# A change to a kernel

A Trainium2 kernel in raw Bass. Each change is traced through the code before it is run; then its result is given, and at the end why.

## The inputs

From the reference program:

~~~python
kernel_name = 'mk_adaln_ffn_d2_seqx_r4_0ea196'
~~~

The reference program's inputs, by name, type and shape:

~~~text
x: float32 [8, 512, 256]
itok_B_0_8: int32 [8]
itok_B_0_7: int32 [8]
L0_cond_W1: float32 [10, 256, 64]
L0_cond_b1: float32 [10, 64]
L0_cond_W2: float32 [10, 64, 256]
L0_cond_b2: float32 [10, 256]
L0_cond_gamma: float32 [10, 256]
L0_cond_beta: float32 [10, 256]
L0_ffn_W1: float32 [1024, 256]
L0_ffn_b1: float32 [1024]
L0_ffn_W2: float32 [256, 1024]
L0_ffn_b2: float32 [256]
L1_cond_weight: float32 [8, 256, 256]
L1_cond_bias: float32 [8, 256]
L1_ffn_w1: float32 [1024, 256]
L1_ffn_conv_w: float32 [1024, 1, 3]
L1_ffn_conv_b: float32 [1024]
L1_ffn_w2: float32 [256, 1024]
~~~

## The kernel

This version passes the check below. Parts that the changes do not touch are left out, as marked.

~~~python
from contextlib import ExitStack
import numpy as np
import concourse.bass as bass
from concourse import mybir
ALU = mybir.AluOpType
ACT = mybir.ActivationFunctionType
AX_X = mybir.AxisListType.X
F32 = mybir.dt.float32
F16 = mybir.dt.float16
BF16 = mybir.dt.bfloat16
I32 = mybir.dt.int32
U16 = mybir.dt.uint16
P = 128
OFFSET = 1536.0
ROUND = float(3 << 22) + 0x6600
QMAX = 127.0
INTEGER = float(3 << 22)
CODE = 128.0
UNIT = 2.0 ** -24
QEPS = 1e-5
LN_EPS = 1e-5
def build_program(nc, t):
    B, S, D = t["x"].shape
    H = t["w1a"].shape[1]
    A = t["cw1"].shape[2]
    L = t["cw1"].shape[0]
    NS = t["cwl1"].shape[0]
    KD = D // P
    KH = H // P
    TB = S // P
    PAIRS = B * TB // 2
    NW = float(H * D)
    assert TB == 4 and KD == 2 and KH == 8 and S == 512 and A == 64 and B % 2 == 0
    with ExitStack() as ctx:
        def sb(name, shape, dt=F32):
            return ctx.enter_context(nc.sbuf_tensor(name, shape, dt))
        def sem(name):
            return ctx.enter_context(nc.semaphore(name))
        def sems(name, n):
            return [sem(f"{name}{k}") for k in range(n)]
        def wait(eng, s, n):
            if isinstance(n, int) and n <= 0:
                return
            eng.wait_ge(s, n)
        psum = ctx.enter_context(nc.psum_tensor("banks", [P, 8, 512], F32))
        def bank(k, n=1):
            return psum[:, k, :] if n == 1 else psum[:, k:k + n, :]
        def bank16(k, dt):
            return psum[:, k, :].bitcast(dt)
        id32 = sb("id32", [P, P])
        id16 = sb("id16", [P, P], F16)
        idb = sb("idb", [P, P], BF16)
        ones = sb("ones", [P, P])
# ... lines 54 to 61 left out
        wsum = sb("wsum", [P, 4])
        tiny = sb("tiny", [P, 1])
        ws = sb("ws", [P, 4])
# ... lines 65 to 71 left out
        w_up0 = tern[0][:, :].rearrange("p (k h) -> p k h", k=KD)
        w_dn0 = tern[1][:, :].rearrange("p (k d) -> p k d", k=KH)
        w_up1 = tern[2][:, :].rearrange("p (k h) -> p k h", k=KD)
        w_dn1 = tern[3][:, :].rearrange("p (k d) -> p k d", k=KH)
        x2T = sb("x2T", [P, TB, KD, P])
        xT = [sb("xT", [P, KD, S]), x2T[:, :, :, :].rearrange("p a k c -> p (a k c)").rearrange("p (k s) -> p k s", k=KD)]
# ... lines 78 to 85 stand in the diff
        xx = [sb("xx", [P, 2, D]), dqb[0][:, :].rearrange("p (a d) -> p a d", a=2)]
        sums = [sb(f"sums{k}", [P, 2]) for k in range(2)]
        nmean = [sb(f"nmean{k}", [P, 2]) for k in range(2)]
        ssq = [sb(f"ssq{k}", [P, 2]) for k in range(2)]
        squares_out = [sb(f"squares{k}", [P, D], BF16)[:, :] for k in range(4)]
        vare = [sb(f"vare{k}", [P, 2]) for k in range(2)]
        rstd = [sb(f"rstd{k}", [P, 2]) for k in range(2)]
        zg = sb("zg", [P, 2, D])
# ... lines 94 to 108 left out
        r1 = [sb(f"r1_{k}", [P, H], U16) for k in range(TB)]
        q1T = [sb(f"q1T{k}", [P, KH, P], BF16) for k in range(TB)]
        b1row, b1rest = g1[1], g1[0]
# ... lines 112 to 119 stand in the diff
        s_ones = sem("s_ones")
        s_hone = sem("s_hone")
        s_raw = sems("s_raw", 4)
        s_wsum = sem("s_wsum")
        s_wtot = sem("s_wtot")
        s_wsc = sem("s_wsc")
        s_low = sem("s_low")
        s_tern = sems("s_tern", 4)
# ... lines 128 to 130 left out
        s_ldid = sem("s_ldid")
        s_ldb2 = sem("s_ldb2")
        s_ids = sem("s_ids")
        s_ldT = sems("s_ldT", 2)
# ... lines 135 to 141 stand in the diff
        s_xx = sem("s_xx")
        s_nmean = sems("s_nmean", PAIR)
        s_ssq = sem("s_ssq")
        s_vare = sem("s_vare")
        s_rstd = sem("s_rstd")
        s_zg = sem("s_zg")
        s_z = sem("s_z")
# ... lines 149 to 153 left out
        s_split = sems("s_split", 3)
        s_qc = sem("s_qc")
        s_zT = sem("s_zT")
        s_qT = sem("s_qT")
# ... lines 158 to 164 left out
        s_r1 = sems("s_r1", TB)
        s_q1T = sems("s_q1T", TB)
# ... lines 167 to 193 left out
        s2 = [sb(f"s2_{k}", [P, 1]) for k in range(2)]
        qs2 = [sb(f"qs2_{k}", [P, 1]) for k in range(2)]
        dq2 = [sb(f"dq2_{k}", [P, 1]) for k in range(TB)]
# ... lines 197 to 205 stand in the diff
        s_tabz = sem("s_tabz")
        s_ldtab = sem("s_ldtab")
        s_subj = sem("s_subj")
        s_table = sem("s_table")
        p_dq2 = sem("p_dq2")
        p_xT = sems("p_xT", 2)
        p_xTe = sems("p_xTe", 2)
        p_lin = sems("p_lin", 2)
        p_y = sems("p_y", 2)
# ... lines 215 to 218 left out
        p_ry = sems("p_ry", 2)
        p_yT = sem("p_yT")
        p_yTe = sem("p_yTe")
        p_bc = sem("p_bc")
        p_bce = sem("p_bce")
# ... lines 224 to 231 left out
        p_cT = sems("p_cT", TB)
        p_silu = sems("p_silu", TB)
        p_am2 = sem("p_am2")
        p_s2 = sem("p_s2")
        p_qs2 = sems("p_qs2", TB)
        p_r2 = sems("p_r2", TB)
        p_q2T = sems("p_q2T", TB)
        p_dn = sems("p_dn", TB)
        p_o = sems("p_o", TB)
        p_st = sems("p_st", 2)
        def item(ap, n):
            return ap[bass.ds(n, 1)].squeeze(0)
        def on(op, b, *k):
            if 0 <= b < B:
                op(b, *k)
        def later(op, b):
            if b > 0:
                on(op, b)
# ... lines 250 to 254 left out
        def pair(b, p):
            return PAIR * b + p + 1
# ... lines 257 to 267 left out
        xT_tiles = t["xT"].rearrange("(k p) (b s) -> b p k s", p=P, b=B)
# ... lines 269 to 273 left out
        def _(sp):
            sp.dma_start(ids_sb[:, 0:B], t["ids0"]).then_inc(s_ids, 16)
            def language(b):
                return sp.value_load(ids_sb[0:1, bass.ds(b, 1)], min_val=0, max_val=L - 1)
            def load_adapter_weights(b):
                par = b % 2
                wait(sp, s_hmm, b - 1)
                wait(sp, s_relu, b - 1)
                lang = language(b)
                sp.dma_start(cw1[par][:, :, :], item(cw1_all, lang)).then_inc(s_ldT[par], 16)
                sp.dma_start(cb1[par][:, :], item(t["cb1"], lang)).then_inc(s_ldcb[par], 16)
            def load_second(b):
                par = b % 2
                lang = language(b)
# ... lines 288 to 302 stand in the diff
                    .then_inc(s_raw[n], 16)
            def transpose1(b, j):
                sp.wait_ge(s_r1[j], b + 1)
                wait(sp, s_dn, tile(b - 1, j))
                sp.dma_start_transpose(q1T[j][:, :, :].bitcast(U16), r1[j][:, :]).then_inc(s_q1T[j], 16)
            def slot1(s):
                on(transpose1, s - 4, 0)
                later(load_adapter_weights, s)
# ... lines 311 to 317 stand in the diff
            def load2(b):
                par = b % 2
                if b == 0:
                    sp.wait_ge(s_ids, 32)
                subj = sp.value_load(ids_sb[0:1, bass.ds(b + B, 1)], min_val=0, max_val=NS - 1)
                wait(sp, p_lin[1], b - 1)
                sp.dma_start(wl1[par][:, :, :], item(wl_all, subj)).then_inc(p_ldw[par], 16)
            def transpose2(b, k):
                sp.wait_ge(p_r2[k], b + 1)
                if b == 0 and k < 2:
                    sp.wait_ge(s_dn, tile(B - 1, k))
                if k >= 2:
                    sp.wait_ge(p_dn[k - 2], b + 1)
                else:
                    wait(sp, p_dn[k + 2], b)
                sp.dma_start_transpose(q2T[k % 2][:, :, :], r2[k % 2][:, :]).then_inc(p_q2T[k], 16)
            def store2(b, k):
                sp.wait_ge(p_o[k], b + 1)
                sp.dma_start(out_tiles[b, k], tokens(b)[:, k, :]).then_inc(p_st[k % 2], 16)
# ... lines 337 to 346 left out
            def load_ids():
                sp.dma_start(ids_sb[:, B:2 * B], t["ids1"]).then_inc(s_ids, 16)
            def load_table():
                sp.wait_ge(s_tabz, 1)
                for r in (32, 64, 96):
                    sp.dma_start(table32[r:r + NS, :], t["bl1"]).then_inc(s_ldtab, 16)
            def load_taps():
                sp.dma_start(taps[:, :, :], t["taps"].rearrange("(k p) j -> p k j", p=P)).then_inc(s_const, 16)
                sp.dma_start(convb[:, :], t["convb"]).then_inc(s_const, 16)
            def load_first_rows():
                sp.dma_start(xT[0][:, :, :], xT_tiles[0]).then_inc(s_ldT[0], 16)
                sp.wait_ge(s_ids, 16)
# ... lines 359 to 370 stand in the diff
                transpose1(6, 1); transpose1(6, 2); transpose1(6, 3); load2(2); transpose1(7, 0)
                transpose1(7, 1); transpose1(7, 2); load2(3); transpose1(7, 3); transpose2(0, 0)
            run(opening, slot1, closing, slot2)
            sp.wait_ge(p_st[0], 32 * B)
            sp.wait_ge(p_st[1], 32 * B)
        @block.scalar
        def _(act):
            act.dma_start(raw[0].rearrange("p (k h) -> p k h", k=KD),
                          t["w1a"].rearrange("(k p) h -> p k h", p=P)).then_inc(s_raw[0], 16)
            act.dma_start(id32[:, :], t["ident"]).then_inc(s_ldid, 16)
# ... lines 381 to 385 left out
            act.dma_start(b2f[:, :], t["b2a"].to_broadcast([P, D])).then_inc(s_ldb2, 16)
            act.wait_ge(s_ones, 1)
            act.activation(tiny[:, :], ones[:, 0:1], ACT.Gelu)
            def scaled_weights(n):
                act.wait_ge(s_wsc, 2 * n + 2)
                act.activation(raw[n], raw[n], ACT.Copy, scale=iws[:, n:n + 1], bias=INTEGER).then_inc(s_wround, 1)
            def ternary(n):
                act.wait_ge(s_wclip, n)
                act.activation(tern[n][:, :], raw[n], ACT.Copy, bias=-INTEGER).then_inc(s_tern[n], 1)
            def identities():
                act.wait_ge(s_ldid, 16)
                act.activation(id16[:, :], id32[:, :], ACT.Copy)
                act.activation(idb[:, :], id32[:, :], ACT.Copy).then_inc(s_ident, 1)
            def weight_sum(n):
                act.wait_ge(s_raw[n], 16)
                wait(act, s_wsum, n)
                act.activation(junk, raw[n], ACT.Abs, accum_out=wsum[:, n:n + 1]).then_inc(s_wsum, 1)
            def bias_leading():
                act.wait_ge(s_wsc, 2)
                act.wait_ge(s_ldb1, 48)
                act.activation(bias9b[:, :], b1row[:, :], ACT.Copy, scale=iws[:, 0:1]).then_inc(s_b1, 1)
                act.wait_ge(s_b1, 1)
                act.activation(b1row[:, :], b1row[:, :], ACT.Copy, scale=iws[:, 0:1]).then_inc(s_b1, 1)
            def bias_middle():
                act.wait_ge(s_b1, 3)
                act.activation(bias9b[64:P, :], b1rest[64:P, :], ACT.Copy).then_inc(s_b1, 1)
            def load_rows(b):
                par = b % 2
                wait(act, s_hmm, b - 1)
                act.dma_start(xT[par][:, :, :], xT_tiles[b]).then_inc(s_ldT[par], 16)
            def load_tokens(b):
                par = b % 2
                wait(act, s_xx, pair(b - 2, 1))
                act.dma_start(tokens(b), x_tiles[b]).then_inc(s_ldx[par], 16)
            def adapter_hidden(b):
# ... lines 421 to 428 stand in the diff
                for k in range(2):
                    ins = act.activation(squares_out[2 * p + k], xx[p][:, k, :], ACT.Square, bias=nmean[p][:, k:k + 1],
                                         accum_out=ssq[p][:, k:k + 1])
                ins.then_inc(s_ssq, 1)
            def round_z(b, p):
                act.wait_ge(s_qsz, pair(b, p))
                wait(act, s_zT, pair(b, p - 1))
                for k in range(2):
                    ins = act.activation(rz[:, k, :], z[p][:, k, :], ACT.Copy, scale=qsz[p][:, k:k + 1], bias=ROUND)
                ins.then_inc(s_rz, 1)
            def untranspose_z(b, p):
# ... lines 440 to 443 left out
                act.activation(qcT[p][:, :, :].rearrange("p a c -> p (a c)"),
                               bank16(BANK_QT, BF16)[:, 512:768], ACT.Copy).then_inc(s_qT, 1)
# ... lines 446 to 452 left out
            def round1(b, j):
                act.wait_ge(s_qs1, tile(b, j))
                wait(act, s_q1T[j], 16 * b)
                act.activation(r1[j][:, :], g1[j % 2][:, :], ACT.Copy, scale=qs1[j % 2][:, 0:1],
                               bias=CODE).then_inc(s_r1[j], 1)
# ... lines 458 to 472 left out
            def lead(b, k):
                act.wait_ge(p_xT[k], b + 1)
                wait(act, p_lin[k], b)
                act.activation(x2T[:, 2 * k:2 * k + 2, :, :].rearrange("p a k c -> p (a k c)"),
                               bank(bank_x(b)), ACT.Copy).then_inc(p_xTe[k], 1)
            def evacuate(b, k):
                act.wait_ge(p_lin[k], b + 1)
                wait(act, p_ry[k], b)
                act.activation(y[:, 2 * k:2 * k + 2, :], bank(bank_y(b)).rearrange("p (a d) -> p a d", a=2),
                               ACT.Copy).then_inc(p_y[k], 1)
            def lead_q(b):
                act.wait_ge(p_yT, b + 1)
                wait(act, p_up, KH * (b - 1))
                act.activation(yT[b % 2][:, :, :], bank16(bank_y(b), F16).rearrange("p (k s) -> p k s", k=KD),
                               ACT.Copy, bias=-OFFSET).then_inc(p_yTe, 1)
            def lead_scales(b):
                act.wait_ge(p_bc, b + 1)
                if b == 0:
                    act.wait_ge(s_zg, PAIRS)
                    act.wait_ge(s_ssq, PAIRS)
                wait(act, p_a, KH * (b - 1))
                act.activation(dqb[b % 2][:, :], bank(bank_x(b)), ACT.Copy).then_inc(p_bce, 1)
# ... lines 495 to 502 left out
            def silu(b, k):
                act.wait_ge(p_cT[k], b + 1)
                if b == 0 and k < 2:
                    act.wait_ge(s_r1[k + 2], B)
                wait(act, p_r2[(k + 2) % TB], b + 1 if k >= 2 else b)
                act.activation(g2[k % 2][:, :], bank(BANK_C, 2), ACT.Silu).then_inc(p_silu[k], 1)
            def round2(b, k):
                act.wait_ge(p_qs2[k], b + 1)
                if b == 0 and k < 2:
                    act.wait_ge(s_q1T[k], 16 * B)
# ... lines 513 to 516 left out
                act.activation(r2[k % 2][:, :], g2[k % 2][:, :], ACT.Copy, scale=qs2[k % 2][:, 0:1],
                               bias=CODE).then_inc(p_r2[k], 1)
            def slot2(s):
# ... lines 520 to 536 left out
                on(last_tap, s - 1, 3)
                on(silu, s - 2, 0)
                on(last_tap, s - 1, 4)
# ... lines 540 to 546 stand in the diff
                gelu(0, 1); untranspose_z(0, 1); squares(2, 0); ternary(1); squares(2, 1); gelu(0, 2)
                round_z(1, 0); adapter_hidden(3); load_rows(4); gelu(0, 3); untranspose_z(1, 0); weight_sum(3)
                scaled_weights(2); round_z(1, 1); load_tokens(4); gelu(1, 0); gelu(1, 1); squares(3, 0)
                squares(3, 1); untranspose_z(1, 1); adapter_hidden(4); round_z(2, 0); scaled_weights(3)
                gelu(1, 2); gelu(1, 3); untranspose_z(2, 0); round_z(2, 1); load_rows(5); ternary(2)
                load_tokens(5); gelu(2, 0); gelu(2, 1); untranspose_z(2, 1); squares(4, 0); round_z(3, 0)
                gelu(2, 2); ternary(3)
# ... lines 554 to 558 left out
                lead(2, 0); last_tap(0, 6); last_tap(0, 7); last_tap(1, 0); evacuate(2, 0); lead(2, 1)
                last_tap(1, 1); last_tap(1, 2); last_tap(1, 3); evacuate(2, 1); last_tap(1, 4); silu(0, 0)
            run(opening, slot1, closing, slot2)
# ... lines 562 to 567 stand in the diff
            pool.memset(table32[:, :], 0.0).then_inc(s_tabz, 1)
            pool.memset(qc[:, :, :, :], 0.0)
            def clipped_weights(n):
# ... lines 571 to 575 left out
            def bias_table():
                pool.wait_ge(s_ldid, 16)
                pool.tensor_tensor(subjects[:, :], id32[:, 32:32 + NS], id32[:, 64:64 + NS], ALU.add).then_inc(s_subj, 1)
                pool.wait_ge(s_subj, 1)
                pool.tensor_tensor(subjects[:, :], subjects[:, :], id32[:, 96:96 + NS], ALU.add).then_inc(s_subj, 1)
# ... lines 581 to 589 left out
            def negative_mean(b, p):
                pool.wait_ge(s_xx, pair(b, p))
                wait(pool, s_ssq, pair(b - 1, p))
                wait(pool, s_zg, pair(b - 1, p))
                pool.tensor_scalar(nmean[p][:, :], sums[p][:, :], -1.0 / D, 0.0, ALU.mult, ALU.add) \
                    .then_inc(s_nmean[p], 1)
            def inverse_deviation(b, p):
                pool.wait_ge(s_ssq, pair(b, p))
                wait(pool, s_z, pair(b - 1, p))
# ... lines 599 to 602 left out
            def residual(b, p):
# ... lines 604 to 606 left out
                pool.wait_ge(s_xx, pair(b, p))
                pool.tensor_tensor(xs[:, n, :, :], xs[:, n, :, :],
                                   b2f[:, :].unsqueeze(1).to_broadcast([P, 2, D]), ALU.add).then_inc(s_xb, 1)
            def split_scales(b, p):
# ... lines 611 to 613 left out
                pool.tensor_copy(parts[0], qsz[p][:, :].unsqueeze(2).to_broadcast([P, 2, 3])).then_inc(s_split[0], 1)
# ... lines 615 to 617 left out
                pool.tensor_copy(parts[1], qsr1[:, :].unsqueeze(2).to_broadcast([P, 2, 3])).then_inc(s_split[2], 1)
                pool.wait_ge(s_split[2], pair(b, p))
                pool.tensor_tensor(parts[2], qsr1[:, :].unsqueeze(2).to_broadcast([P, 2, 3]),
                                   qc[:, :, 1:2, 1].to_broadcast([P, 2, 3]), ALU.subtract).then_inc(s_qc, 1)
            def scale_of_up1(b, p):
                if b == 0:
                    pool.wait_ge(s_wsc, 1)
                pool.wait_ge(s_sz, pair(b, p))
                wait(pool, s_gelu, tile(b - 1, 2 * p + 1))
                pool.tensor_scalar(dqz[p][:, :], sz[p], ws[:, 0:1], 0.0, ALU.mult, ALU.add).then_inc(s_dqz, 1)
# ... lines 628 to 632 left out
            def scale_of_down1(b, j):
                if b == 0:
                    pool.wait_ge(s_wsc, 3)
# ... lines 636 to 639 left out
            def column_sums(n):
# ... lines 641 to 643 left out
                pool.tensor_tensor(colpart[:, :, :], w[:, 0:4, :], w[:, 4:8, :], ALU.add).then_inc(s_colpart, 1)
# ... lines 645 to 648 left out
                pool.tensor_tensor(colsum[n][:, :], colpart[:, 0, :], colpart[:, 1, :], ALU.add).then_inc(s_colsum, 1)
            def round_y(b, k):
                wait(pool, p_yT, b)
                pool.wait_ge(p_qsy, b + 1)
                for j in (2 * k, 2 * k + 1):
                    ins = pool.tensor_scalar(ry[:, j, :], y[:, j, :], qsy[:, j:j + 1], ROUND, ALU.mult, ALU.add)
# ... lines 655 to 664 left out
            def middle_tap(b, f):
# ... lines 666 to 671 left out
                pool.tensor_scalar(mid[f // 2 % 2][:, f % 2, :], apad[:, f, 1:S + 1], taps[:, f, 1:2],
                                   convb[:, f:f + 1], ALU.mult, ALU.add).then_inc(p_mid, 1)
            def tap_sum(b, q):
# ... lines 675 to 677 left out
                pool.tensor_tensor(c[:, 2 * q:2 * q + 2, :], c[:, 2 * q:2 * q + 2, :],
                                   mid[q % 2][:, :, :], ALU.add).then_inc(p_sum, 1)
            def round2(b, k):
# ... lines 681 to 685 left out
                pool.tensor_scalar(r2[k % 2][:, :], g2[k % 2][:, :], qs2[k % 2][:, 0:1], CODE,
                                   ALU.mult, ALU.add).then_inc(p_r2[k], 1)
# ... lines 688 to 751 left out
                scale_of_down(0, 0); tap_sum(1, 1); middle_tap(1, 4); middle_tap(1, 5); middle_tap(1, 6)
                middle_tap(1, 7); tap_sum(1, 2); tap_sum(1, 3)
            run(opening, slot1, closing, slot2)
# ... lines 755 to 760 stand in the diff
                    .then_inc(s_wsc, 1)
                dve.wait_ge(s_wsc, 2 * n + 1)
                dve.tensor_scalar(thr[:, n:n + 1], ws[:, n:n + 1], 0.5, None, ALU.mult)
                dve.tensor_scalar(nthr[:, n:n + 1], ws[:, n:n + 1], -0.5, None, ALU.mult)
                dve.reciprocal(iws[:, n:n + 1], ws[:, n:n + 1]).then_inc(s_wsc, 1)
            def ternary(n):
                dve.wait_ge(s_wsc, 2 * n + 2)
                dve.wait_ge(s_raw[n], 16)
                dve.tensor_scalar(lowb, raw[n], nthr[:, n:n + 1], None, ALU.is_lt).then_inc(s_low, 1)
                dve.wait_ge(s_low, n + 1)
                dve.scalar_tensor_tensor(out=tern[n][:, :], in0=raw[n], scalar=thr[:, n:n + 1],
                                         in1=lowb, op0=ALU.is_gt, op1=ALU.subtract).then_inc(s_tern[n], 1)
# ... lines 773 to 775 left out
            def add_adapted(b, p):
                dve.wait_ge(s_admm, pair(b, p))
                dve.wait_ge(s_ldx[b % 2], 16 * (b // 2 + 1))
                wait(dve, s_zg, pair(b - 1, p))
                wait(dve, s_ssq, pair(b - 1, p))
                for k in range(2):
                    ins = dve.scalar_tensor_tensor(out=xx[p][:, k, :], in0=bank(BANK_AD)[:, k * D:(k + 1) * D],
                                                   scalar=1.0, in1=xs[:, PAIR * b + p, k, :], op0=ALU.mult,
                                                   op1=ALU.add, accum_out=sums[p][:, k:k + 1])
# ... lines 785 to 795 stand in the diff
                dve.wait_ge(s_rstd, pair(b, p))
# ... lines 797 to 803 stand in the diff
                dve.tensor_reduce(amz[p], z[p][:, :, :], AX_X, ALU.max, apply_absolute_value=True) \
                    .then_inc(s_amz, 1)
            def scale_z(b, p):
                dve.wait_ge(s_amz, pair(b, p))
                wait(dve, s_dqz, pair(b - 1, p))
                dve.tensor_scalar(sz[p], amz[p], QEPS, 1.0 / QMAX, ALU.max, ALU.mult).then_inc(s_sz, 1)
# ... lines 810 to 827 left out
            def final1(b, j):
# ... lines 829 to 832 left out
                dve.scalar_tensor_tensor(out=xs[:, PAIR * b + p, k, :], in0=bank(BANK_DN)[:, k * D:(k + 1) * D],
                                         scalar=dq1[j][:, 0:1], in1=xs[:, PAIR * b + p, k, :],
                                         op0=ALU.mult, op1=ALU.add).then_inc(s_x1, 1)
# ... lines 836 to 843 left out
            def scale_y(b):
                wait(dve, p_dqy, b)
                dve.wait_ge(p_amy, b + 1)
                dve.tensor_scalar(sy, amy, QEPS, 1.0 / QMAX, ALU.max, ALU.mult).then_inc(p_sy, 1)
# ... lines 848 to 852 left out
            def dequant(b, f):
                dve.wait_ge(p_up, KH * b + f + 1)
                dve.wait_ge(p_bce, b + 1)
# ... lines 856 to 858 left out
            def first_tap(b, f):
# ... lines 860 to 862 left out
                dve.scalar_tensor_tensor(out=conv[b % 2][:, f, :], in0=apad[:, f, 0:S],
                                         scalar=taps[:, f, 0:1], in1=bank(BANK_U[(KH * b + f) % 3]),
                                         op0=ALU.mult, op1=ALU.add).then_inc(p_first, 1)
# ... lines 866 to 879 left out
            def final2(b, k):
                dve.wait_ge(p_dn[k], b + 1)
                dve.wait_ge(p_dq2, TB * b + k + 1)
                dve.scalar_tensor_tensor(out=tokens(b)[:, k, :], in0=bank(BANK_D2)[:, (k % 2) * D:(k % 2 + 1) * D],
                                         scalar=dq2[k][:, 0:1], in1=tokens(b)[:, k, :],
                                         op0=ALU.mult, op1=ALU.add).then_inc(p_o[k], 1)
# ... lines 886 to 914 left out
            def slot2(s):
# ... lines 916 to 945 left out
                on(first_tap, s, 0)
                on(first_tap, s, 1)
                on(absmax2, s - 2, 3)
# ... lines 949 to 955 stand in the diff
                absmax1(0, 0); inverse_z(1, 0); scale1(0, 0); absmax1(0, 1); inverse1(0, 0); add_adapted(2, 1)
                weight_scale(2); normalise(1, 1); scale1(0, 1); absmax_z(1, 1); inverse1(0, 1); centre(2, 0)
                scale_z(1, 1); absmax1(0, 2); normalise(2, 0); inverse_z(1, 1); absmax1(0, 3); scale1(0, 2)
                absmax_z(2, 0); add_adapted(3, 0); inverse1(0, 2); centre(2, 1); scale_z(2, 0); scale1(0, 3)
                add_adapted(3, 1); inverse1(0, 3); final1(0, 0); normalise(2, 1); inverse_z(2, 0); absmax1(1, 0)
                weight_scale(3); absmax1(1, 1); scale1(1, 0); final1(0, 1); inverse1(1, 0); absmax_z(2, 1)
                scale1(1, 1); centre(3, 0); final1(0, 2); inverse1(1, 1); scale_z(2, 1); normalise(3, 0)
# ... lines 963 to 984 left out
        @block.tensor
        def _(pe):
            pe.wait_ge(s_ones, 1)
            pe.wait_ge(s_hone, 1)
            for _ in range(14):
                pe.matmul(bank(BANK_UP + 3)[:, 0:P], ones[:, :], ones[:, :], start=True, stop=True)
            batches, totals = [], []
            def weight_total(n):
# ... lines 993 to 1011 stand in the diff
                par = b % 2
                pe.wait_ge(s_relu, b + 1)
                pe.wait_ge(s_ldw2[par], 32 * (b // 2 + 1))
                wait(pe, s_xx, pair(b, p - 1))
                for k in range(2):
                    c = (2 * p + k) * P
                    ins = pe.matmul(bank(BANK_AD)[:, k * D:(k + 1) * D], hT[:, c:c + P], cw2[par][:, :],
                                    start=True, stop=True)
                ins.then_inc(s_admm, 1)
            def transpose_z(b, p):
                if b == 0:
                    pe.wait_ge(s_ident, 2)
                pe.wait_ge(s_rz, pair(b, p))
                pe.wait_ge(s_qc, pair(b, p))
                wait(pe, s_qT, pair(b, p - 1))
                r16 = rz[:, :, :].bitcast(F16)
                for k in range(2):
                    for c in range(KD):
                        pe.transpose(bank16(BANK_QT, F16)[:, (k * KD + c) * P:(k * KD + c + 1) * P],
                                     r16[:, k, 2 * c * P:2 * (c + 1) * P:2], id16[:, :])
                for k in range(2):
                    ins = pe.transpose(bank16(BANK_QT, BF16)[:, 512 + k * P:512 + (k + 1) * P],
                                       qc[:, k, :, :].rearrange("p i j -> p (i j)"), idb[:, :])
                ins.then_inc(s_zT, 1)
            def up1(b, j):
                p, k = j // 2, j % 2
                if b == 0:
                    pe.wait_ge(s_tern[0], 1)
                    pe.wait_ge(s_b1, 5)
                    pe.wait_ge(s_wsc, 4)
                pe.wait_ge(s_qT, pair(b, p))
                wait(pe, s_gelu, tile(b, j - 2))
                for m in range(2):
                    o = bank(BANK_UP + 2 * k + m)
                    for c in range(KD):
                        pe.matmul(o, qT[p][:, k, c, :], w_up0[:, c, m * 512:(m + 1) * 512], start=(c == 0), stop=False)
                    ins = pe.matmul(o, qcT[p][:, k, :], bias9b[:, m * 512:(m + 1) * 512], start=False, stop=True)
                ins.then_inc(s_up, 1)
            def down1(b, j):
                k = j % 2
                if b == 0:
                    pe.wait_ge(s_tern[1], 1)
                    pe.wait_ge(s_uncode, 1)
                    pe.wait_ge(s_colsum, 1)
                pe.wait_ge(s_q1T[j], 16 * (b + 1))
                wait(pe, s_x1, tile(b, j - 1))
                o = bank(BANK_DN)[:, k * D:(k + 1) * D]
                for c in range(KH):
                    pe.matmul(o, q1T[j][:, c, :].bitcast(F16), w_dn0[:, c, :], start=(c == 0), stop=False)
                ins = pe.matmul(o, uncode[:, :], colsum[1][:, :], start=False, stop=True)
                ins.then_inc(s_dn, 1)
            def slot1(s):
# ... lines 1064 to 1066 left out
                once(s, B, transpose_x, 0, 0)
                on(adapter_out, s, 0)
                on(down1, s - 4, 3)
                once(s, B, transpose_x, 0, 1)
                on(up1, s - 2, 0)
                on(down1, s - 3, 0)
                on(transpose_z, s - 2, 1)
# ... lines 1074 to 1089 stand in the diff
                    for j in range(KD):
                        c = (a * KD + j) * P
                        ins = pe.transpose(bank(bank_x(b))[:, c:c + P], tokens(b)[:, 2 * k + a, j * P:(j + 1) * P],
                                           id32[:, :])
                ins.then_inc(p_xT[k], 1)
            def linear(b, k):
                par = b % 2
                pe.wait_ge(p_xTe[k], b + 1)
# ... lines 1098 to 1106 stand in the diff
                if b == 0 and k == 0:
                    pe.wait_ge(s_ids, 32)
                    pe.wait_ge(s_subj, 2)
                    pe.wait_ge(s_table, 4)
                subj = pe.value_load(ids_sb[0:1, bass.ds(b + B, 1)], min_val=0, max_val=NS - 1)
                for a in range(2):
                    for j in range(KD):
                        pe.matmul(bank(bank_y(b))[:, a * D:(a + 1) * D], x2T[:, 2 * k + a, j, :],
                                        wl1[par][:, j, :], start=(j == 0), stop=False)
                    ins = pe.matmul(bank(bank_y(b))[:, a * D:(a + 1) * D],
                                    subjects[:, bass.ds(subj, 1)].to_broadcast([P, P]), table[:, :],
                                    start=False, stop=True)
                ins.then_inc(p_lin[k], 1)
            def transpose_y(b):
# ... lines 1121 to 1124 left out
                for k in range(TB):
                    for j in range(KD):
                        c = (j * TB + k) * P
                        ins = pe.transpose(bank16(bank_y(b), F16)[:, c:c + P],
                                           r16[:, k, 2 * j * P:2 * (j + 1) * P:2], id16[:, :])
                ins.then_inc(p_yT, 1)
            def spread_scales(b):
                pe.wait_ge(p_dqy, b + 1)
                pe.wait_ge(p_xTe[1], b + 1)
                for k in range(TB):
                    ins = pe.transpose(bank(bank_x(b))[:, k * P:(k + 1) * P],
                                       dqy[:, k:k + 1].to_broadcast([P, P]), id32[:, :])
                ins.then_inc(p_bc, 1)
            def up(b, f):
                if b == 0 and f == 0:
                    pe.wait_ge(s_gelu, tile(B - 1, TB - 2))
# ... lines 1141 to 1148 stand in the diff
                                    yT[b % 2][:, k, :], start=(k == 0), stop=(k == KD - 1))
                ins.then_inc(p_up, 1)
            def transpose_conv(b, k):
                if k == 0:
                    pe.wait_ge(p_sum, TB * b + TB)
                    if b == 0:
                        pe.wait_ge(s_gelu, tile(B - 1, TB - 1))
# ... lines 1156 to 1158 left out
                for f in range(KH):
                    ins = pe.transpose(bank(BANK_C + f // KT)[:, (f % KT) * P:(f % KT + 1) * P],
                                       conv[b % 2][:, f, k * P:(k + 1) * P], id32[:, :])
                ins.then_inc(p_cT[k], 1)
            def down2(b, k):
                if b == 0 and k == 0:
                    pe.wait_ge(s_x1, tile(B - 1, TB - 1))
# ... lines 1166 to 1174 left out
                ins = pe.matmul(o, uncode[:, :], colsum[3][:, :], start=False, stop=True)
                ins.then_inc(p_dn[k], 1)
            def slot2(s):
# ... lines 1178 to 1194 left out
                on(down2, s - 3, 2)
                on(transpose_conv, s - 2, 2)
                on(spread_scales, s)
# ... lines 1198 to 1210 stand in the diff
                up1(7, 1); transpose_z(7, 1); spread_scales(0); down1(6, 1); transpose_y(0); up1(7, 2)
                up1(7, 3); transpose_x(1, 0); up(0, 0); up(0, 1); up(0, 2); transpose_x(1, 1); linear(1, 0)
                down1(6, 2); linear(1, 1); up(0, 3); up(0, 4); up(0, 5); down1(6, 3); spread_scales(1)
                down1(7, 0); transpose_y(1); up(0, 6); transpose_x(2, 0); up(0, 7); up(1, 0); linear(2, 0)
                transpose_x(2, 1); up(1, 1); up(1, 2); up(1, 3); down1(7, 1); linear(2, 1); up(1, 4)
                transpose_conv(0, 0); up(1, 5); up(1, 6); transpose_conv(0, 1); down1(7, 2); spread_scales(2)
                up(1, 7); transpose_conv(0, 2); down1(7, 3); transpose_y(2)
            run(opening, slot1, closing, slot2)
def kernel(x, itok_B_0_8, itok_B_0_7, L0_cond_W1, L0_cond_b1, L0_cond_W2, L0_cond_b2, L0_cond_gamma,
# ... lines 1220 to 1226 left out
    B, S, D = x.shape
# ... lines 1228 to 1258 left out
~~~

## The check

Each version is built for the chip and then run in the instruction-level simulator with its race detector on. The run must end, and the outputs must be finite and agree with the reference within bounds. A version can fail by a data race, a semaphore race, a deadlock, NaN or inf, wrong values, a read of memory that it has not written, or a refusal by the build. The simulator fills memory that was never written with NaN and refuses most reads of bytes that still belong to an earlier tile. The race detector takes semaphore waits and drains, with what follows from them, as order. Queue order serves between TensorE's matmuls and transposes, except in the row-tile case below; on another engine it does not order a compute instruction's write after an earlier compute instruction's read, whatever the distance. It also counts as data races, when nothing orders them, two engines on one PSUM bank and 32-partition quadrant, reads included; two matmuls from different row tiles of one tiling mode into one bank and quadrant; and two Pool instructions in which different Q7 cores both read or both write the same 16 partitions, the cores being counted from each operand's start partition. A wait on an engine's compute instruction covers its earlier compute instructions. Most reads of SBUF or PSUM bytes last written under another tensor's name are refused, padding included.

## Change 1, to the kernel above

~~~diff
--- before.py
+++ after.py
@@ -78,8 +78,11 @@
         cw1 = [sb(f"cw1_{k}", [P, KD, A]) for k in range(2)]
         cb1 = [sb(f"cb1_{k}", [A, 1]) for k in range(2)]
         cw2 = [sb(f"cw2_{k}", [A + 1, D]) for k in range(2)]
-        gam = [sb(f"gam{k}", [P, D]) for k in range(2)]
-        bet = [sb(f"bet{k}", [P, D]) for k in range(2)]
+        affine = sb("affine", [L, 2, D])
+        affineT = sb("affineT", [P, 2 * KD, B])
+        row_of = sb("row_of", [L, 1])
+        langs = sb("langs", [L, B], I32)
+        chosen = sb("chosen", [L, B])
         dqb = [sb(f"dqb{k}", [P, S]) for k in range(2)]
         mid_all = [sb(f"mid{k}", [P, 2 * S + 1]) for k in range(2)]
         hT = sb("hT", [A + 1, S])
@@ -112,8 +115,11 @@
         xs = sb("xs", [P, PAIRS, 2, D])
         lowb = mid_all[0][:, 0:H].bitcast(BF16)
         junk = mid_all[1][:, 0:H].bitcast(BF16)
-        BANK_AD, BANK_DN, BANK_QT, BANK_UP, BANK_IN = 0, 1, 2, 3, 7
-        BANK_TOTAL = [BANK_UP + 3, BANK_UP + 3, BANK_IN, BANK_IN]
+        BANK_AD, BANK_DN, BANK_QT, BANK_UP, BANK_GB = 0, 1, 2, 3, 7
+        BANK_TOTAL = [BANK_UP + 3, BANK_UP + 3, BANK_AD, BANK_AD]
+        columns = bank(BANK_GB)[:, 0:2 * KD * B].rearrange("p (c b) -> p c b", b=B)
+        gam = bank(BANK_GB)[:, 0:D]
+        bet = bank(BANK_GB)[:, D:2 * D]
         PAIR = TB // 2
         s_const = sem("s_const")
         s_ident = sem("s_ident")
@@ -135,7 +141,13 @@
         s_ldcb = sems("s_ldcb", 2)
         s_ldw2 = sems("s_ldw2", 2)
         s_ldx = sems("s_ldx", 2)
-        s_ldgb = sems("s_ldgb", 2)
+        s_ldgb = sem("s_ldgb")
+        s_langs = sem("s_langs")
+        s_rowof = sem("s_rowof")
+        s_chosen = sem("s_chosen")
+        s_gbc = sem("s_gbc")
+        s_gbT = sem("s_gbT")
+        s_gb = sem("s_gb")
         s_hmm = sem("s_hmm")
         s_relu = sem("s_relu")
         s_admm = sem("s_admm")
@@ -197,9 +209,9 @@
         mid = [mid_all[k][:, 1:2 * S + 1].rearrange("p (r s) -> p r s", r=2) for k in range(2)]
         BANK_C, BANK_D2 = 5, 1
         def bank_x(b):
-            return BANK_IN if b == 0 else 0
+            return 0
         def bank_y(b):
-            return BANK_AD if b == 0 else 2
+            return BANK_GB if b == 0 else 2
         BANK_U = [3, 4, 7]
         KT = KH // 2
         p_ldw = sems("p_ldw", 2)
@@ -288,15 +300,11 @@
                 wait(sp, s_admm, pair(b - 2, 1))
                 sp.dma_start(cw2[par][0:A, :], item(t["cw2"], lang)).then_inc(s_ldw2[par], 16)
                 sp.dma_start(cw2[par][A:A + 1, :], t["cb2"][bass.ds(lang, 1), :]).then_inc(s_ldw2[par], 16)
-            def load_norm(b):
-                par = b % 2
-                lang = language(b)
-                wait(sp, s_zg, pair(b - 2, 1))
-                wait(sp, s_z, pair(b - 2, 1))
-                sp.dma_start(gam[par][:, :], t["gamma"][bass.ds(lang, 1), :].to_broadcast([P, D])) \
-                    .then_inc(s_ldgb[par], 16)
-                sp.dma_start(bet[par][:, :], t["beta"][bass.ds(lang, 1), :].to_broadcast([P, D])) \
-                    .then_inc(s_ldgb[par], 16)
+            def load_langs():
+                sp.dma_start(langs[:, :], t["ids0"].to_broadcast([L, B])).then_inc(s_langs, 16)
+            def load_affine():
+                sp.dma_start(affine[:, 0, :], t["gamma"]).then_inc(s_ldgb, 16)
+                sp.dma_start(affine[:, 1, :], t["beta"]).then_inc(s_ldgb, 16)
             def load_weights(n):
                 sp.dma_start(raw[n].rearrange("p (k h) -> p k h", k=[KD, KH][n % 2]),
                              t[["w1a", "w2a", "w1b", "w2b"][n]].rearrange("(k p) h -> p k h", p=P)) \
@@ -311,7 +319,6 @@
                 on(transpose1, s - 4, 1)
                 later(load_second, s)
                 on(transpose1, s - 4, 2)
-                later(load_norm, s - 1)
                 once(s, B, load2, 0)
                 on(transpose1, s - 4, 3)
                 once(s, B, load2, 1)
@@ -359,12 +366,13 @@
             def load_first_tokens():
                 sp.dma_start(tokens(0), x_tiles[0]).then_inc(s_ldx[0], 16)
             load_first_rows()
+            load_langs()
             def opening():
-                load_adapter_weights(0); load_second(0); load_first_tokens(); load_norm(0)
+                load_adapter_weights(0); load_second(0); load_first_tokens(); load_affine()
                 load_adapter_weights(1); load_weights(1); load_second(1); load_weights(2)
-                load_adapter_weights(2); load_norm(1); load_taps(); load_second(2); load_second(3)
-                load_adapter_weights(3); load_norm(2); load_weights(3); load_adapter_weights(4); load_second(4)
-                load_table(); transpose1(0, 0); transpose1(0, 1); transpose1(0, 2); load_norm(3); load_ids()
+                load_adapter_weights(2); load_taps(); load_second(2); load_second(3)
+                load_adapter_weights(3); load_weights(3); load_adapter_weights(4); load_second(4)
+                load_table(); transpose1(0, 0); transpose1(0, 1); transpose1(0, 2); load_ids()
                 transpose1(0, 3)
             def closing():
                 transpose1(5, 0); transpose1(5, 1); transpose1(5, 2); transpose1(5, 3); transpose1(6, 0)
@@ -421,8 +429,11 @@
                 act.wait_ge(s_hmm, b + 1)
                 act.wait_ge(s_ldcb[b % 2], 16 * (b // 2 + 1))
                 wait(act, s_admm, pair(b - 1, 1))
-                act.activation(hT[0:A, :], bank(BANK_IN)[0:A, :], ACT.Relu, bias=cb1[b % 2][:, 0:1]) \
+                act.activation(hT[0:A, :], bank(BANK_AD)[0:A, :], ACT.Relu, bias=cb1[b % 2][:, 0:1]) \
                     .then_inc(s_relu, 1)
+            def affine_columns():
+                act.wait_ge(s_gbc, 1)
+                act.activation(affineT[:, :, :], columns, ACT.Copy).then_inc(s_gbT, 1)
             def squares(b, p):
                 act.wait_ge(s_nmean[p], b + 1)
                 wait(act, s_rstd, pair(b - 1, p))
@@ -540,7 +551,7 @@
                 on(evacuate, s, 1)
                 on(round2, s - 3, 3)
             def opening():
-                weight_sum(0); load_rows(1); bias_leading(); adapter_hidden(0); load_tokens(1); bias_middle()
+                weight_sum(0); load_rows(1); bias_leading(); adapter_hidden(0); load_tokens(1); affine_columns(); bias_middle()
                 identities(); load_rows(2); squares(0, 0); load_tokens(2); squares(0, 1); adapter_hidden(1)
                 weight_sum(1); load_rows(3); round_z(0, 0); weight_sum(2); untranspose_z(0, 0); squares(1, 0)
                 squares(1, 1); adapter_hidden(2); scaled_weights(1); round_z(0, 1); gelu(0, 0); load_tokens(3)
@@ -562,6 +573,8 @@
         @block.gpsimd
         def _(pool):
             pool.memset(ones[:, :], 1.0).then_inc(s_ones, 1)
+            pool.iota(row_of[:, :], pattern=[[0, 1]], base=0, channel_multiplier=1,
+                      allow_small_or_imprecise_dtypes=True).then_inc(s_rowof, 1)
             pool.memset(nhalf[:, :], -0.5).then_inc(s_ident, 1)
             pool.memset(uncode[:, :], -CODE * UNIT).then_inc(s_uncode, 1)
             pool.memset(b1row[:, :], 0.0).then_inc(s_b1z, 1)
@@ -755,6 +768,10 @@
         @block.vector
         def _(dve):
             dve.memset(hT[A:A + 1, :], 1.0).then_inc(s_hone, 1)
+            def choose_languages():
+                dve.wait_ge(s_langs, 16)
+                dve.wait_ge(s_rowof, 1)
+                dve.tensor_scalar(chosen[:, :], langs[:, :], row_of[:, 0:1], None, ALU.is_equal).then_inc(s_chosen, 1)
             def weight_scale(n):
                 dve.wait_ge(s_wtot, n + 1)
                 dve.tensor_scalar(ws[:, n:n + 1], psum[:, BANK_TOTAL[n], n:n + 1], 1.0 / NW, QEPS, ALU.mult, ALU.max) \
@@ -785,11 +802,11 @@
                 ins.then_inc(s_xx, 1)
             def centre(b, p):
                 dve.wait_ge(s_nmean[p], b + 1)
-                dve.wait_ge(s_ldgb[b % 2], 32 * (b // 2 + 1))
+                dve.wait_ge(s_gb, b + 1)
                 wait(dve, s_z, pair(b, p - 1))
                 for k in range(2):
                     ins = dve.scalar_tensor_tensor(out=zg[:, k, :], in0=xx[p][:, k, :], scalar=nmean[p][:, k:k + 1],
-                                                   in1=gam[b % 2][:, :], op0=ALU.add, op1=ALU.mult)
+                                                   in1=gam, op0=ALU.add, op1=ALU.mult)
                 ins.then_inc(s_zg, 1)
             def normalise(b, p):
                 dve.wait_ge(s_zg, pair(b, p))
@@ -797,7 +814,7 @@
                 wait(dve, s_rz, pair(b - 1, p))
                 for k in range(2):
                     ins = dve.scalar_tensor_tensor(out=z[p][:, k, :], in0=zg[:, k, :], scalar=rstd[p][:, k:k + 1],
-                                                   in1=bet[b % 2][:, :], op0=ALU.mult, op1=ALU.add)
+                                                   in1=bet, op0=ALU.mult, op1=ALU.add)
                 ins.then_inc(s_z, 1)
             def absmax_z(b, p):
                 dve.wait_ge(s_z, pair(b, p))
@@ -949,7 +966,7 @@
                 on(final2, s - 2, 0)
                 on(dequant, s, 3)
             def opening():
-                weight_scale(0); ternary(0); add_adapted(0, 0); centre(0, 0); add_adapted(0, 1); normalise(0, 0)
+                choose_languages(); weight_scale(0); ternary(0); add_adapted(0, 0); centre(0, 0); add_adapted(0, 1); normalise(0, 0)
                 absmax_z(0, 0); scale_z(0, 0); inverse_z(0, 0); centre(0, 1); add_adapted(1, 0); normalise(0, 1)
                 weight_scale(1); add_adapted(1, 1); absmax_z(0, 1); bias_last(); scale_z(0, 1); centre(1, 0)
                 normalise(1, 0); inverse_z(0, 1); centre(1, 1); absmax_z(1, 0); add_adapted(2, 0); scale_z(1, 0)
@@ -993,19 +1010,35 @@
                 pe.wait_ge(s_wsum, n + 1)
                 wait(pe, s_wsc, 2 * n - 1)
                 if n >= 2:
-                    wait(pe, s_relu, len(batches))
+                    wait(pe, s_xx, pair(len(batches) - 1, 1))
                     totals.append(n)
                 pe.matmul(psum[:, BANK_TOTAL[n], n:n + 1], ones[:, :], wsum[:, n:n + 1], start=True, stop=True) \
                     .then_inc(s_wtot, 1)
+            def affine_columns():
+                pe.wait_ge(s_ldgb, 32)
+                pe.wait_ge(s_chosen, 1)
+                for c in range(2 * KD):
+                    ins = pe.matmul(columns[:, c, :], affine[:, c // KD, (c % KD) * P:(c % KD + 1) * P], chosen[:, :],
+                                    start=True, stop=True)
+                ins.then_inc(s_gbc, 1)
+            def affine_rows(b):
+                if b == 0:
+                    pe.wait_ge(s_gbT, 1)
+                    pe.wait_ge(s_ldid, 16)
+                wait(pe, s_z, pair(b - 1, 1))
+                for c in range(2 * KD):
+                    ins = pe.transpose(bank(BANK_GB)[:, c * P:(c + 1) * P],
+                                       affineT[:, c, b:b + 1].to_broadcast([P, P]), id32[:, :])
+                ins.then_inc(s_gb, 1)
             def adapter_in(b):
                 par = b % 2
                 pe.wait_ge(s_ldT[par], 32 * (b // 2 + 1))
-                wait(pe, s_relu, b)
+                wait(pe, s_xx, pair(b - 1, 1))
                 if totals:
                     pe.wait_ge(s_wsc, 2 * totals[-1] + 1)
                 batches.append(b)
                 for k in range(KD):
-                    ins = pe.matmul(bank(BANK_IN)[0:A, :], cw1[par][:, k, :], xT[par][:, k, :],
+                    ins = pe.matmul(bank(BANK_AD)[0:A, :], cw1[par][:, k, :], xT[par][:, k, :],
                                     start=(k == 0), stop=(k == KD - 1))
                 ins.then_inc(s_hmm, 1)
             def adapter_out(b, p):
@@ -1074,16 +1107,16 @@
                 on(adapter_out, s, 1)
                 on(up1, s - 2, 1)
                 on(down1, s - 3, 1)
+                on(affine_rows, s)
                 on(up1, s - 2, 2)
                 on(down1, s - 3, 2)
             def transpose_x(b, k):
                 pe.wait_ge(s_x1, tile(b, 2 * k + 1))
                 if k == 0:
                     if b == 0:
-                        pe.wait_ge(s_relu, B)
+                        pe.wait_ge(s_xx, PAIRS)
                     else:
                         pe.wait_ge(p_bce, b)
-                        pe.wait_ge(p_yTe, 1)
                 else:
                     pe.wait_ge(p_xTe[0], b + 1)
                 for a in range(2):
@@ -1098,9 +1131,10 @@
                 pe.wait_ge(p_ldw[par], 16 * (b // 2 + 1))
                 if k == 0:
                     if b == 0:
-                        pe.wait_ge(s_xx, PAIRS)
+                        pe.wait_ge(s_z, PAIRS)
+                    elif b == 1:
+                        pe.wait_ge(s_qT, PAIRS)
                     else:
-                        pe.wait_ge(s_qT, PAIRS)
                         pe.wait_ge(p_yTe, b)
                 else:
                     pe.wait_ge(p_y[0], b + 1)
@@ -1141,8 +1175,6 @@
                     pe.wait_ge(s_tern[2], 1)
                 pe.wait_ge(p_yTe, b + 1)
                 g = KH * b + f
-                if g == 2:
-                    pe.wait_ge(p_bce, 1)
                 wait(pe, p_first, g - 2)
                 for k in range(KD):
                     ins = pe.matmul(bank(BANK_U[g % 3]), w_up1[:, k, f * P:(f + 1) * P],
@@ -1198,13 +1230,13 @@
                 on(transpose_y, s)
                 on(down2, s - 3, 3)
             def opening():
-                weight_total(0); adapter_in(0); adapter_out(0, 0); adapter_out(0, 1); adapter_in(1)
-                adapter_out(1, 0); weight_total(1); adapter_out(1, 1); transpose_z(0, 0); adapter_in(2)
-                up1(0, 0); adapter_out(2, 0); up1(0, 1); transpose_z(0, 1); adapter_out(2, 1); weight_total(2)
+                weight_total(0); adapter_in(0); affine_columns(); adapter_out(0, 0); affine_rows(0); adapter_out(0, 1); adapter_in(1)
+                adapter_out(1, 0); weight_total(1); adapter_out(1, 1); affine_rows(1); transpose_z(0, 0); adapter_in(2)
+                up1(0, 0); adapter_out(2, 0); up1(0, 1); transpose_z(0, 1); adapter_out(2, 1); weight_total(2); affine_rows(2)
                 up1(0, 2); adapter_in(3); up1(0, 3); transpose_z(1, 0); adapter_out(3, 0); up1(1, 0)
-                adapter_out(3, 1); down1(0, 0); up1(1, 1); down1(0, 1); weight_total(3); transpose_z(1, 1)
+                adapter_out(3, 1); down1(0, 0); up1(1, 1); down1(0, 1); affine_rows(3); weight_total(3); transpose_z(1, 1)
                 adapter_in(4); down1(0, 2); up1(1, 2); adapter_out(4, 0); up1(1, 3); transpose_z(2, 0)
-                down1(0, 3); adapter_out(4, 1); up1(2, 0); up1(2, 1); transpose_z(2, 1); down1(1, 0)
+                down1(0, 3); adapter_out(4, 1); affine_rows(4); up1(2, 0); up1(2, 1); transpose_z(2, 1); down1(1, 0)
                 down1(1, 1); up1(2, 2); down1(1, 2)
             def closing():
                 linear(0, 0); transpose_z(7, 0); down1(5, 3); up1(6, 3); linear(0, 1); down1(6, 0); up1(7, 0)
~~~

### Trace

**Step 1. Hunks in order.**
- Buffers: `gam`/`bet` (four [P, D] SBUF tiles) go. `affine`, `affineT`, `row_of`, `langs`, `chosen` arrive.
- Banks: `BANK_IN` goes. Bank 7 becomes `BANK_GB` and holds `columns`, later `gam`/`bet`. Totals 2 and 3 move to bank 0.
- Semaphores: `s_ldgb` becomes single. `s_langs`, `s_rowof`, `s_chosen`, `s_gbc`, `s_gbT`, `s_gb` are new.
- `bank_x(b)` is always 0; `bank_y(0)` is 7.
- SP: `load_norm` goes; `load_langs` and `load_affine` come.
- ACT: the ReLU reads bank 0; `affine_columns` copies `columns`.
- Pool: an iota. DVE: `choose_languages`, and PSUM `in1` in `centre` and `normalise`.
- PE: `affine_columns`, `affine_rows`, and new waits in `weight_total`, `adapter_in`, `transpose_x`, `linear`, `up`.
- PE and DVE orders are changed.

**Step 2. New operands and first writers.** `langs` is [L, B], filled by one DMA (16). `row_of` is written by the iota. `choose_languages` waits for both, then writes all of `chosen`. `affine` is written in two halves, 16 + 16, and PE waits `s_ldgb` 32. Each column matmul has K = L, M = 128, N = B = 8, and writes `columns[:, c, :]`; four of them give 32 fp32 columns. ACT waits `s_gbc` and fills all of `affineT`. No unwritten byte is read. The scalar operand `row_of` is [L, 1] fp32 against int32 ids; small ids convert exactly.

**Step 3. Values.** `affine_rows` transposes `affineT[:, c, b:b+1]` broadcast to [P, P], so row i, column j holds entry j for every i. c = 0, 1 fill columns 0–255 from gamma (`c // KD` = 0); c = 2, 3 fill 256–511 from beta. `gam` is 0:D and `bet` D:2D, which matches. The column matmuls each use `start=True` on disjoint columns with no accumulation, so the bit clearing described in the Trainium skill's PSUM page costs nothing.

**Step 4. Operand legality.** `centre` takes `xx` from SBUF and `gam` from PSUM; `normalise` takes `zg` and `bet`. The PSUM page allows VectorE one tensor input from PSUM; the scalars are [P, 1] pointers. Both are legal. The bank holds exactly 512 fp32 values. SBUF loses 4 KiB per partition and gains a little over 2 KiB, so space shrinks.

**Step 5. Bank 7 in the first phase.** Could PE rewrite the rows while DVE reads? `affine_rows(b)` waits `s_z` at `pair(b-1, 1)`, which is 2, 4, 6 for b = 1, 2, 3 and 14 for b = 7. That increment is on `normalise(b-1, 1)`, and the earlier `centre` calls are covered with it. `affine_rows(0)` waits `s_gbT`, so ACT has finished with `columns`. `centre(b, p)` waits `s_gb` ≥ b + 1. Reads and writes of bank 7 alternate under waits.

**Step 6. Bank 0 now has three writers.** `adapter_in(b)` waits `s_xx` at `pair(b-1, 1)`, the last DVE read of the previous batch. `adapter_out(b, 0)` waits `s_relu` b + 1, after the ACT read. `adapter_out(b, 1)` waits `s_xx` for p = 0. `weight_total(2)` runs with `batches` = [0, 1, 2] and waits `s_xx` 6; `adapter_in(3)` then waits `s_wsc` 5, set by the DVE read of that total. `weight_total(3)` waits `s_xx` 8 and `adapter_in(4)` waits `s_wsc` 7. No pair of engines meets here.

**Step 7. Second phase banks.** `transpose_x(0, 0)` writes bank 0 after `s_xx` 16; the wait covers earlier DVE reads, and each ReLU precedes its batch's `adapter_out`. `transpose_x(1, 0)` waits `p_bce` 1, ACT's last read of bank 0 for batch 0. The dropped `p_yTe` wait protected bank 0 as the old `bank_y(0)`; that is now bank 7. `linear(0, 0)` writes bank 7 after `s_z` 16, the last read of `bet`. `linear(1, 0)` writes bank 2 after `s_qT` 16; for b = 2 it waits `p_yTe` 2, the last read of bank 2 by `lead_q(1)`. `up(0, 2)` writes bank 7; the removed `p_bce` wait belonged to the old `bank_x(0)`, and `p_yTe` ≥ 1 now says `lead_q(0)` has read bank 7.

**Step 8. Deadlock at the start.** PE: `weight_total(0)`, `adapter_in(0)`, `affine_columns`. The last needs `chosen`, which is first on DVE, and `load_affine`, which follows only ungated loads. ACT reaches its `affine_columns` after `bias_leading` (`s_wsc` 2 from `weight_scale(0)`) and `adapter_hidden(0)`. DVE's `centre(0, 0)` precedes `add_adapted(0, 1)`; PE has `affine_rows(0)` before `adapter_out(0, 1)`, so it is fed. `adapter_in(1)` then waits `s_xx` 2, which comes.

**Step 9. Deadlock further on.**
- `affine_rows(1)` needs `normalise(0, 1)`. DVE before it needs only `adapter_out(1, 0)`, and ACT's `squares(0, 1)` precedes its second adapter item.
- `adapter_in(2)` needs `add_adapted(1, 1)`, behind `weight_scale(1)`; `weight_total(1)` is already issued.
- `weight_total(2)` needs `add_adapted(2, 1)`, behind `scale1(0, 0)` and `absmax1(0, 1)`; `up1(0, 0)` and `up1(0, 1)` are already issued.
- `affine_rows(2)` needs `normalise(1, 1)`, which sits after `weight_scale(2)`; PE has `weight_total(2)` before it. The reverse order would have hung.
- `affine_rows(3)` needs `normalise(2, 1)`, behind `final1(0, 0)` and `inverse1(0, 3)`; `down1(0, 0)` and `up1(0, 3)` are issued. `weight_scale(3)` comes later on DVE, and `weight_total(3)` later on PE.
- `affine_rows(4)` needs `normalise(3, 1)`, whose place on DVE is in left-out lines. Its `s_rz` need, `round_z(2, 1)`, takes `transpose_z(2, 0)`, issued before.

**Step 10. Slots and closing.** `affine_rows(7)` in slot 7 waits `s_z` 14, and `linear(0, 0)` waits `s_z` 16 instead of `s_xx` 16. Could DVE stand before `normalise(7, 1)` on work that PE issues after `linear(0, 0)`, such as `down1(5, 3)` or `up1(6, 3)`? The deciding DVE lines are left out. The printed opening puts `normalise(2, 1)` before `absmax1(1, 0)` and just after `final1(0, 0)`; that pattern at batch 7 lies ahead of both. `round_z(6, 1)` takes `transpose_z(6, 0)`, while slot 8 issues `transpose_z(6, 1)`. Nothing printed forms a cycle. At s = 8, `on` drops `affine_rows(8)`.

**Step 11. Removed waits on SP.** The `load_norm` waits on `s_zg` and `s_z` guarded only the removed buffers. The value loads of ids keep `sp.wait_ge(s_ids, 16)` in `load_first_rows`.

**Step 12. Weighing.** The riskiest new access is the PE rewrite of bank 7 beside DVE's reads, closed by `wait(pe, s_z, pair(b - 1, 1))`; after it comes the reuse of bank 0, closed by the `s_xx` waits. The remaining doubt is a cycle through unseen DVE order around `normalise(3, 1)` and `normalise(7, 1)`. The forecast is that the version passes.

Verdict before the run: it passes the check (chance of passing: 85 in 100).

### Result

The version passed the check.

## Why change 1 passed

A near version failed with a data race:

~~~text
PsumBankConflict: PSUM bank conflict (core 0): PE WRITE(banks) and the earlier DVE READ(banks) both use PSUM bank 2, partitions 0-31, and nothing orders them: the earlier instruction is DVE instruction #26 and engine PE is only synchronized with DVE instructions through #25.
Prior Instruction I-2774 : DVE TensorScalarPtr wait:S[s_wtot]>=2 out=[dt.float32@ws_set+1:[[4, 128], [1, 1]]] in=[dt.float32@banks_set+1409:[[4096, 128], [1, 1]], 0.000003814697265625, 0.00001] op0=AluOpType.mult reverse0=False op1=AluOpType.max reverse1=False apply_transpose=False is_tensor_scalar_addr=False is_scalar_tensor_tensor=False is_tensor_tensor_scan=False negate_second_output=False  update:S[s_wsc]++1
[cut]
~~~

From that version to this one (the hunks that bear on the fault; one other is left out):

~~~diff
--- before.py
+++ after.py
@@ -117,5 +117,5 @@
         junk = mid_all[1][:, 0:H].bitcast(BF16)
         BANK_AD, BANK_DN, BANK_QT, BANK_UP, BANK_GB = 0, 1, 2, 3, 7
-        totals = bank(BANK_QT)[:, 384:388]
+        BANK_TOTAL = [BANK_UP + 3, BANK_UP + 3, BANK_AD, BANK_AD]
         columns = bank(BANK_GB)[:, 0:2 * KD * B].rearrange("p (c b) -> p c b", b=B)
         gam = bank(BANK_GB)[:, 0:D]
@@ -775,5 +775,5 @@
             def weight_scale(n):
                 dve.wait_ge(s_wtot, n + 1)
-                dve.tensor_scalar(ws[:, n:n + 1], totals[:, n:n + 1], 1.0 / NW, QEPS, ALU.mult, ALU.max) \
+                dve.tensor_scalar(ws[:, n:n + 1], psum[:, BANK_TOTAL[n], n:n + 1], 1.0 / NW, QEPS, ALU.mult, ALU.max) \
                     .then_inc(s_wsc, 1)
                 dve.wait_ge(s_wsc, 2 * n + 1)
@@ -1006,7 +1006,12 @@
             for _ in range(14):
                 pe.matmul(bank(BANK_UP + 3)[:, 0:P], ones[:, :], ones[:, :], start=True, stop=True)
+            batches, totals = [], []
             def weight_total(n):
                 pe.wait_ge(s_wsum, n + 1)
-                pe.matmul(totals[:, n:n + 1], ones[:, :], wsum[:, n:n + 1], start=True, stop=True) \
+                wait(pe, s_wsc, 2 * n - 1)
+                if n >= 2:
+                    wait(pe, s_xx, pair(len(batches) - 1, 1))
+                    totals.append(n)
+                pe.matmul(psum[:, BANK_TOTAL[n], n:n + 1], ones[:, :], wsum[:, n:n + 1], start=True, stop=True) \
                     .then_inc(s_wtot, 1)
             def affine_columns():
@@ -1030,4 +1035,7 @@
                 pe.wait_ge(s_ldT[par], 32 * (b // 2 + 1))
                 wait(pe, s_xx, pair(b - 1, 1))
+                if totals:
+                    pe.wait_ge(s_wsc, 2 * totals[-1] + 1)
+                batches.append(b)
                 for k in range(KD):
                     ins = pe.matmul(bank(BANK_AD)[0:A, :], cw1[par][:, k, :], xT[par][:, k, :],
@@ -1225,7 +1233,7 @@
                 weight_total(0); adapter_in(0); affine_columns(); adapter_out(0, 0); affine_rows(0); adapter_out(0, 1); adapter_in(1)
                 adapter_out(1, 0); weight_total(1); adapter_out(1, 1); affine_rows(1); transpose_z(0, 0); adapter_in(2)
-                up1(0, 0); adapter_out(2, 0); up1(0, 1); transpose_z(0, 1); adapter_out(2, 1); affine_rows(2); weight_total(2)
+                up1(0, 0); adapter_out(2, 0); up1(0, 1); transpose_z(0, 1); adapter_out(2, 1); weight_total(2); affine_rows(2)
                 up1(0, 2); adapter_in(3); up1(0, 3); transpose_z(1, 0); adapter_out(3, 0); up1(1, 0)
-                adapter_out(3, 1); affine_rows(3); down1(0, 0); up1(1, 1); down1(0, 1); weight_total(3); transpose_z(1, 1)
+                adapter_out(3, 1); down1(0, 0); up1(1, 1); down1(0, 1); affine_rows(3); weight_total(3); transpose_z(1, 1)
                 adapter_in(4); down1(0, 2); up1(1, 2); adapter_out(4, 0); up1(1, 3); transpose_z(2, 0)
                 down1(0, 3); adapter_out(4, 1); affine_rows(4); up1(2, 0); up1(2, 1); transpose_z(2, 1); down1(1, 0)
~~~

The easiest break is the PSUM home of the weight totals, which PE must not rewrite while DVE reads them. In the near version they sat in `bank(BANK_QT)[:, 384:388]`. The message's `banks_set+1409` is 2·512 + 384 + 1, so the prior read is `weight_scale(1)` in bank 2. The PE write is likely `transpose_z(0, 0)`. `affine_rows(1)` waits for `normalise(0, 1)`, the DVE work just before `weight_scale(1)`, which fits "synchronized with DVE instructions through #25"; the next covering wait, `s_xx` 4 in `adapter_in(2)`, comes only after the transposes.

The passing version uses `BANK_TOTAL = [BANK_UP + 3, BANK_UP + 3, BANK_AD, BANK_AD]`. Totals 0 and 1 lie in bank 6. `wait(pe, s_wsc, 2 * n - 1)` orders total 1 after the read of total 0, and `pe.wait_ge(s_wsc, 4)` in `up1` orders bank 6's reuse. Totals 2 and 3 lie in bank 0, fenced by `wait(pe, s_xx, pair(len(batches) - 1, 1))` and, in `adapter_in`, by the `s_wsc` wait on `totals[-1]`.

The deciding rule, stated by the check, the message and the Trainium skill's PSUM page, is that two engines on one bank and quadrant need an order, even at disjoint columns.

On a chip. No chip run of this version is shown, and a pass in the simulator leaves that open.

The trace in hindsight. The forecast was right. Step 1 is wrong in one item: it lists a new wait in `up`, where the diff only removes the `p_bce` wait, as step 7 says. 

Step 6 decided most: its recounted waits, `s_xx` 6 and 8 and `s_wsc` 5 and 7, guard totals 2 and 3 in bank 0. Totals 0 and 1 in bank 6, the counterpart of the near version's fault, were not traced.

Step 9's remark that the reverse order "would have hung" agrees with the printed DVE order: `normalise(1, 1)` follows `weight_scale(2)`. The near version has `affine_rows(2); weight_total(2)`, so it would likely hang after its race (not run); the passing version has the order swapped.

Steps 9 and 10 rested on left-out DVE lines around `normalise(3, 1)` and on a pattern extended to batch 7. The pass settles both doubts for the simulator only.

To carry over. When a small PSUM result shares a bank with another stage, find the next PE write to that bank and quadrant, whatever its columns, and the wait that covers the DVE read before it. When a wait is added to PE, check that DVE can reach its increment without PE work issued later.
